# A change to a kernel

A Trainium2 kernel in raw Bass. Each change is traced through the code before it is run; then its result is given, and at the end why.

## The inputs

The reference program's inputs, by name, type and shape:

~~~text
x: float32 [32, 112, 256]
ctx_1024: float32 [32, 375, 256]
L0_attn_norm_w: float32 [256]
L0_attn_norm_b: float32 [256]
L0_attn_qkv_w: float32 [768, 256]
L0_attn_qkv_b: float32 [768]
L0_attn_proj_w: float32 [256, 256]
L0_attn_proj_b: float32 [256]
L0_xattn_w_cq: float32 [256]
L0_xattn_b_cq: float32 []
L0_xattn_w_c: float32 [256]
L0_xattn_b_c: float32 []
L0_xattn_w_q: float32 [256]
L0_xattn_b_q: float32 []
L0_xattn_W_l: float32 [256, 1024]
L0_xattn_b_l: float32 [256]
L0_ffn_gate_w: float32 [8, 256]
L0_ffn_correction_bias: float32 [8]
L0_ffn_Wg: float32 [8, 256, 128]
L0_ffn_Wu: float32 [8, 256, 128]
L0_ffn_Wd: float32 [8, 128, 256]
L0_ffn_Wg_s: float32 [256, 128]
L0_ffn_Wu_s: float32 [256, 128]
L0_ffn_Wd_s: float32 [128, 256]
~~~

## The kernel

This version passes the check below. Parts that the changes do not touch are left out, as marked.

~~~python
from contextlib import ExitStack
import numpy as np
import concourse.bass as bass
from concourse import mybir
F32 = mybir.dt.float32
F32R = mybir.dt.float32r
ALU = mybir.AluOpType
ACT = mybir.ActivationFunctionType
AX = mybir.AxisListType.X
P = 128
STREAMS = 4
LN_EPS = 1e-5
NEXP = 8
EXPERT_SCALE = 2.5
ROUTE_TINY = 1e-20
FFN_TOKENS = 512
FFN_TILES = FFN_TOKENS // P
def f32(ap):
    return ap.bitcast(F32)
def decoder_layer(nc, x, ctx, ctx_t, norm_w, norm_b, qkv_wt, qk_b, v_b, proj_wt, proj_b, w_cq, b_cq, w_c, b_c,
                  w_q, b_q, wl_t, b_l, gate_t, corr, wg, wu, wd, wg_s, wu_s, wd_s, ident_in, tri8_in,
                  tri4_in, diag_in, out):
    B, L, D = x.shape
    S = ctx.shape[1]
    KB = D // P
    I = wg.shape[2]
    G = STREAMS
    NGRP = B // G
    SB = 125
    NSB = S // SB
    SP_ = S + S % 2
    TOK = G * L
    ATT_SCALE = float(1.0 / np.sqrt(L))
    NT = B * L
    NG2 = NT // FFN_TOKENS
    NE = NEXP + 1
    assert D == 256 and I == P and NSB * SB == S and NG2 * FFN_TOKENS == NT and NG2 % 2 == 1
    x2_dram = nc.dram_tensor("x2_scratch", (NT, D), F32, kind="Internal").ap()
    cw_dram = nc.dram_tensor("cw_scratch", (2, NEXP, FFN_TOKENS), F32, kind="Internal").ap()
    def mm3(pe, dst, a_hi, a_lo, b_hi, b_lo, first, last, **kw):
        pe.matmul(dst, a_lo, b_hi, start=first, stop=False, **kw)
        pe.matmul(dst, a_hi, b_lo, start=False, stop=False, **kw)
        return pe.matmul(dst, a_hi, b_hi, start=False, stop=last, **kw)
    outer = ExitStack()
    with outer:
        bank = [outer.enter_context(nc.psum_tensor(f"bank{n}", [P, 512], F32)) for n in range(8)]
        ident = outer.enter_context(nc.sbuf_tensor("ident", [P, P], F32))
        held = outer.enter_context(nc.sbuf_tensor("held", [P, 1 + STREAMS], F32))
        x2_st = outer.enter_context(nc.semaphore("x2_stored"))
        with ExitStack() as c1:
            def sb(name, shape, dt=F32):
                return c1.enter_context(nc.sbuf_tensor(name, shape, dt))
            def sem(name):
                return c1.enter_context(nc.semaphore(name))
            v_bank = bank[4:6]
            m_bank = bank[6]
            ctxf = sb("ctxf", [P, G, NSB, D])
# ... lines 58 to 77 left out
            hh = sb("hh", [L, G, D])
# ... lines 79 to 93 left out
            ctxtf = sb("ctxtf", [P, G, KB, S])
# ... lines 95 to 131 left out
            t_q, q2c_ok, x4_ok, x4_hi_ok, x4_lo_ok = sem("q2c_transposed"), sem("q2c_ready"), sem("x4_ready"), sem("x4_hi_ready"), sem("x4_lo_ready")
            z_mm, x2_ok = sem("z_product"), sem("x2_ready")
            smx_raw, smx2_raw, b_sum_ok = sem("scores_max_raw"), sem("sim_max_raw"), sem("b_sum_ready")
            NSETUP = 15
            x_tiles = x.rearrange("b t d -> t b d")
            x2_tiles = x2_dram.rearrange("(b t) d -> t b d", t=L)
            LN1_STEPS = 10
            block = c1.enter_context(nc.Block())
            @block.sync
            def _(sp):
                sp.dma_start(xt[:, :, :], x_tiles[:, 0:G, :]).then_inc(x_in, 16)
                sp.dma_start(ident[:, :], ident_in).then_inc(w_in, 16)
                sp.dma_start(nw[:, :], norm_w).then_inc(w_in, 16)
                sp.dma_start(nb[:, :], norm_b).then_inc(w_in, 16)
                sp.dma_start(wqkv_f[:, :, :], qkv_wt.rearrange("(k p) n -> p k n", p=P)).then_inc(w_in, 16)
                sp.dma_start(qk_bias0[:, :], qk_b.partition_broadcast(L)).then_inc(w_in, 16)
                sp.dma_start(v_bias0[:, :], v_b).then_inc(w_in, 16)
                sp.dma_start(wp_f[:, :, :], proj_wt.rearrange("(k p) n -> p k n", p=P)).then_inc(w_in, 16)
                sp.dma_start(wl_f[:, :, :], wl_t.rearrange("(k p) n -> p k n", p=P)).then_inc(w_in, 16)
                sp.dma_start(pb_wide[:, :], proj_b.partition_broadcast(L)).then_inc(w_in, 16)
                sp.dma_start(bl_wide[:, :], b_l.partition_broadcast(L)).then_inc(w_in, 16)
                sp.dma_start(wc_wide[:, :], w_c.partition_broadcast(L)).then_inc(w_in, 16)
                sp.dma_start(wcq[:, :], w_cq).then_inc(w_in, 16)
                sp.dma_start(wq[:, :], w_q).then_inc(w_in, 16)
                sp.dma_start(diag[:, :, :], diag_in.partition_broadcast(L)).then_inc(w_in, 16)
                for n, b in enumerate((b_cq, b_c, b_q)):
                    sp.dma_start(b3[:, n:n + 1], b.partition_broadcast(L)).then_inc(w_in, 16)
                def group(i, last):
                    batch = sp.snap(G * i)
                    for j in range(G):
                        if j == 0:
                            sp.wait_ge(cx_lo_ok, G * i)
                            sp.wait_ge(w_in, 16)
                        sp.dma_start(ctxtf[:, j, :, :], ctx_t[bass.ds(batch + j, 1)].rearrange("o (k p) s -> p (o k) s", p=P)).then_inc(cx_in[j], 16)
                        sp.dma_start(ctxf[0:SB, j, :, :], ctx[bass.ds(batch + j, 1)].rearrange("o (k p) d -> p (o k) d", p=SB)).then_inc(cx_in[j], 16)
                    if not last:
                        sp.wait_ge(hh_ok, G * (i + 1))
                        sp.wait_ge(res0_ok, G * (i + 1))
                        sp.wait_ge(w_in, 16)
                        sp.dma_start(xt[:, :, :], x_tiles[:, bass.ds(batch + G, G), :]).then_inc(x_in, 16)
                    sp.wait_ge(x2_ok, G * (i + 1))
                    sp.wait_ge(w_in, 16)
                    sp.dma_start(x2_tiles[:, bass.ds(batch, G), :], x1[:, :, :]).then_inc(x2_st, 16)
                sp.wait_ge(w_split, 2 * (KB + 2))
                sp.wait_ge(bias_mm, 1)
                with sp.Fori(0, NGRP - 1) as i:
                    group(i, False)
                group(NGRP - 1, True)
                sp.wait_ge(x2_st, 16 * NGRP)
            @block.tensor
            def _(pe):
                pe.wait_ge(wide, 1)
# ... lines 184 to 189 left out
                last.then_inc(bias_mm, 1)
                pe.wait_ge(bias_ok, 2)
                pe.wait_ge(w_split, 2 * (KB + 2))
                def group(i):
                    ev = [G * i + j + 1 for j in range(G)]
                    for j in range(G):
                        pe.wait_ge(hh_ok, ev[j])
                        pe.wait_ge(x2_ok, G * i)
                        for k in range(KB):
                            last = pe.transpose(bank[j][:, k * L:(k + 1) * L], hh[:, j, k * P:(k + 1) * P], ident[0:L, 0:L])
                        last.then_inc(t_h, 1)
                    for j in range(G):
                        pe.wait_ge(h_lo_ok, ev[j])
                        for k in range(KB):
# ... lines 204 to 300 left out
                            last = mm3(pe, zb, x4_hi[:, j, k, :], x4_lo[:, j, k, :], wl_hi[:, 3 * KB + k, :],
                                       wl_lo[:, 3 * KB + k, :], False, k == KB - 1)
                        last.then_inc(z_mm, 1)
                with pe.Fori(0, NGRP - 1) as i:
                    group(i)
                group(NGRP - 1)
            @block.scalar
            def _(act):
                def residual(g):
                    act.wait_ge(x_in, 16 * (g + 1))
                    act.wait_ge(ln1_step, LN1_STEPS * (g + 1))
                    act.wait_ge(x1_ok, G * g)
                    for j in range(G):
                        act.activation(res[:, j, :], xt[:, j, :], ACT.Identity, bias=ln1[:, 9, j:j + 1],
                                       scale=ln1[:, 7, j:j + 1]).then_inc(res0_ok, 1)
                def context_hi(i, j):
                    act.wait_ge(cx_in[j], 32 * (i + 1))
                    act.wait_ge(c2q_mm, G * i)
                    act.activation(ctxt_hi[:, j, :, 0:S], ctxtf[:, j, :, :], ACT.Copy)
                    act.activation(ctx_hi[:, j, :, :], ctxf[0:SB, j, :, :], ACT.Copy).then_inc(cx_hi_ok, 1)
                def group(i, last):
                    ev = [G * i + j + 1 for j in range(G)]
                    for j in range(G):
                        act.wait_ge(t_h, ev[j])
                        act.activation(h_hi[:, :, j * L:(j + 1) * L], bank[j][:, 0:KB * L].rearrange("p (k t) -> p k t", k=KB),
                                       ACT.Copy).then_inc(h_hi_ok, 1)
                    context_hi(i, 0)
                    for j in range(G):
                        act.wait_ge(qk_f_ok, ev[j])
                        act.activation(op_hi[j][0:L, :], tmp[j][0:L, :], ACT.Copy).then_inc(qk_hi_ok, 1)
                    for half in range(KB):
                        act.wait_ge(v_mm, KB * i + half + 1)
                        act.activation(v_hi[:, half, :], v_bank[half][:, 0:TOK], ACT.Identity,
                                       bias=v_bias[:, half:half + 1]).then_inc(v_hi_ok, 1)
                    context_hi(i, 1)
                    for j in range(G):
                        act.wait_ge(smx_ok, ev[j])
                        for half in range(KB):
                            n = slice(half * D, (half + 1) * D)
                            e = act.activation(tmp[j][:, n], bank[j][:, n], ACT.Exp, bias=smx[:, j, half:half + 1], scale=ATT_SCALE,
                                               accum_out=ssum[:, j, half:half + 1])
                        e.then_inc(exp_ok, 1)
                    for j in range(G):
                        act.wait_ge(w_f_ok, ev[j])
                        act.activation(op_hi[j][:, :], tmp[j][:, :], ACT.Copy).then_inc(w_hi_ok, 1)
                    context_hi(i, 2)
                    for j in range(G):
                        act.wait_ge(g_mm, ev[j])
                        act.activation(op_hi[j][:, :], bank[j][:, :], ACT.Copy).then_inc(g_hi_ok, 1)
                    context_hi(i, 3)
                    for j in range(G):
                        act.wait_ge(t_c, ev[j])
                        tc = bank[j][:, 0:KB * L].rearrange("p (k t) -> p k t", k=KB)
                        act.activation(ct[:, j, :, :], tc, ACT.Copy).then_inc(ct_ok, 1)
                        act.activation(c_hi[:, j, :, :], tc, ACT.Copy).then_inc(c_hi_ok, 1)
                    for j in range(G):
                        act.wait_ge(ctw_ok, ev[j])
                        act.activation(cw_hi[:, j, :, :], ctw[:, j, :, :], ACT.Copy).then_inc(cw_hi_ok, 1)
                    for j in range(G):
                        act.wait_ge(smx2_ok, ev[j])
                        act.activation(tmp[j][0:L, 0:S], bank[j][0:L, 0:S], ACT.Exp, bias=smx2[:, j:j + 1],
                                       accum_out=ssum2[:, j:j + 1]).then_inc(exp2_ok, 1)
                    for j in range(G):
                        act.wait_ge(t_a, ev[j])
                        act.activation(op_hi[j][0:SB, 0:NSB * L], bank[j][0:SB, 0:NSB * L], ACT.Copy).then_inc(a_hi_ok, 1)
                    act.wait_ge(mneg_ok, i + 1)
                    act.activation(mexp[:, :], m_bank[0:G, 0:L], ACT.Exp, bias=mneg[:, :], accum_out=msum[:, :]).then_inc(mexp_ok, 1)
                    for j in range(G):
                        act.wait_ge(c2q_mm, ev[j])
                        act.activation(tmp[j][0:L, 0:D], bank[j][0:L, 0:D], ACT.Copy).then_inc(c2q_ok, 1)
                    for j in range(G):
                        act.wait_ge(t_x, ev[j])
                        act.activation(op_hi[j][:, 0:2 * KB * L], bank[j][:, 0:2 * KB * L], ACT.Copy).then_inc(x_hi_ok, 1)
                    act.wait_ge(x4_ok, i + 1)
                    act.activation(x4_hi[:, :, :, :], x4[:, :, :, :], ACT.Copy).then_inc(x4_hi_ok, 1)
                    if not last:
                        residual(i + 1)
# ... lines 378 to 383 left out
            def _(pool):
                def ln1_scalars(g):
                    pool.wait_ge(mv1_ok, G * (g + 1))
                    pool.wait_ge(res0_ok, G * g)
                    pool.wait_ge(hh_ok, G * g)
                    mean, var = mv1[:, :, 0], mv1[:, :, 1]
                    row = [ln1[:, n, :] for n in range(10)]
                    done = [0]
                    def step(ins):
                        done[0] += 1
                        ins.then_inc(ln1_step, 1)
                        if done[0] < LN1_STEPS:
                            pool.wait_ge(ln1_step, LN1_STEPS * g + done[0])
                    step(pool.tensor_tensor(row[0], var, eps[:, :], ALU.add))
                    step(pool.tensor_tensor(row[1], row[0], mhalf[:, :], ALU.pow))
                    step(pool.tensor_tensor(row[2], var, row[1], ALU.mult))
                    step(pool.tensor_tensor(row[3], row[2], row[1], ALU.mult))
                    step(pool.tensor_tensor(row[4], row[3], eps[:, :], ALU.add))
                    step(pool.tensor_tensor(row[5], row[4], mhalf[:, :], ALU.pow))
                    step(pool.tensor_tensor(row[6], row[5], row[1], ALU.mult))
                    step(pool.tensor_tensor(row[7], row[1], one[:, :], ALU.add))
                    step(pool.tensor_tensor(row[8], mean, row[1], ALU.mult))
                    step(pool.tensor_tensor(row[9], row[8], mone[:, :], ALU.mult))
                def residual_bias(g):
                    for j in range(G):
                        pool.wait_ge(res0_ok, G * g + j + 1)
                        pool.tensor_tensor(res[:, j, :], res[:, j, :], pb_wide[:, :], ALU.add).then_inc(res_ok, 1)
                def context_lo(i, j):
                    pool.wait_ge(cx_hi_ok, G * i + j + 1)
                    pool.tensor_tensor(ctxt_lo[:, j, :, 0:S], ctxtf[:, j, :, :], f32(ctxt_hi[:, j, :, 0:S]), ALU.subtract)
                    pool.tensor_tensor(ctx_lo[:, j, :, :], ctxf[0:SB, j, :, :], f32(ctx_hi[:, j, :, :]), ALU.subtract).then_inc(cx_lo_ok, 1)
                def group(i, last):
                    ev = [G * i + j + 1 for j in range(G)]
                    for j in range(G):
                        pool.wait_ge(qk_hi_ok, ev[j])
                        pool.tensor_tensor(op_lo[j][0:L, :], tmp[j][0:L, :], f32(op_hi[j][0:L, :]), ALU.subtract).then_inc(qk_lo_ok, 1)
                    context_lo(i, 0)
                    context_lo(i, 1)
                    context_lo(i, 2)
                    context_lo(i, 3)
                    if not last:
                        ln1_scalars(i + 1)
                    for j in range(G):
                        pool.wait_ge(mv2_ok, ev[j])
                        pool.tensor_tensor(r2a[:, j:j + 1], mv2[:, j, 1:2], eps[:, j:j + 1], ALU.add).then_inc(r2a_ok, 1)
                        pool.wait_ge(r2a_ok, ev[j])
                        pool.tensor_tensor(r2[:, j:j + 1], r2a[:, j:j + 1], mhalf[:, j:j + 1], ALU.pow).then_inc(r2_ok, 1)
                    for j in range(G):
                        pool.wait_ge(ct_ok, ev[j])
                        pool.tensor_tensor(pheld[:, j:j + 1], one[:, 0:1], one[:, 0:1], ALU.add)
                        for k in range(KB):
                            w = pool.tensor_scalar(ctw[:, j, k, :], ct[:, j, k, :], wcq[:, k:k + 1], wq[:, k:k + 1], ALU.mult, ALU.add)
                        w.then_inc(ctw_ok, 1)
                    for j in range(G):
                        pool.wait_ge(c_ok, ev[j])
                        pool.tensor_tensor(x1[:, j, :], x1[:, j, :], bl_wide[:, :], ALU.add).then_inc(x1b_ok, 1)
                    if not last:
                        residual_bias(i + 1)
                pool.wait_ge(w_in, 16 * (NSETUP + 2))
                pool.wait_ge(consts, 6)
                ln1_scalars(0)
                residual_bias(0)
# ... lines 446 to 449 left out
            def _(dve):
                def ln1_moments(g):
                    dve.wait_ge(x_in, 16 * (g + 1))
                    dve.wait_ge(ln1_step, LN1_STEPS * g)
                    for j in range(G):
                        dve.bn_stats(st1[:, j, :], xt[:, j, :]).then_inc(st1_ok, 1)
                    dve.wait_ge(st1_ok, G * (g + 1))
                    dve.tensor_copy(held[0:L, 0:1], mhalf[:, 0:1])
                    for j in range(G):
                        dve.bn_aggr(mv1[:, j, :], st1[:, j, :]).then_inc(mv1_ok, 1)
                def normalise_h(g):
                    dve.wait_ge(ln1_step, LN1_STEPS * (g + 1))
                    dve.wait_ge(t_h, G * g)
                    for j in range(G):
                        dve.tensor_scalar(hh[:, j, :], xt[:, j, :], mv1[:, j, 0:1], ln1[:, 6, j:j + 1], ALU.subtract,
                                          ALU.mult).then_inc(hh_ok, 1)
                def group(i, last):
                    ev = [G * i + j + 1 for j in range(G)]
# ... lines 468 to 498 left out
                        dve.wait_ge(g_hi_ok, ev[j])
                        dve.tensor_tensor(op_lo[j][:, :], bank[j][:, :], f32(op_hi[j][:, :]), ALU.subtract).then_inc(g_lo_ok, 1)
                    dve.wait_ge(res_ok, G * (i + 1))
                    dve.wait_ge(x2_st, 16 * i)
                    for j in range(G):
                        dve.wait_ge(ao_mm, ev[j])
                        dve.tensor_tensor(x1[:, j, :], bank[j][0:L, 0:D], res[:, j, :], ALU.add).then_inc(x1_ok, 1)
                        dve.wait_ge(x1_ok, ev[j])
                        dve.bn_stats(st2[:, j, :], x1[:, j, :]).then_inc(st2_ok, 1)
                        dve.wait_ge(st2_ok, ev[j])
# ... lines 509 to 514 left out
                    for j in range(G):
# ... lines 516 to 518 left out
                        dve.wait_ge(c_ok, ev[j])
                        if j:
                            dve.wait_ge(rdot_ok, ev[j - 1])
                        else:
                            dve.wait_ge(rdot_ok, G * i)
                        dve.scalar_tensor_tensor(cwc[:, :], c[:, j, :], 1.0, wc_wide[:, :], ALU.mult, ALU.mult,
                                                 accum_out=rdot[:, j:j + 1]).then_inc(rdot_ok, 1)
                    for j in range(G):
                        dve.wait_ge(cw_hi_ok, ev[j])
# ... lines 528 to 576 left out
                    for j in range(G):
                        dve.wait_ge(z_mm, ev[j])
                        dve.wait_ge(x1b_ok, ev[j])
                        dve.tensor_tensor(x1[:, j, :], bank[j][0:L, 0:D], x1[:, j, :], ALU.add).then_inc(x2_ok, 1)
                dve.memset(mhalf[:, :], -0.5).then_inc(consts, 1)
                dve.memset(eps[:, :], LN_EPS).then_inc(consts, 1)
                dve.memset(one[:, :], 1.0).then_inc(consts, 1)
                dve.memset(mone[:, :], -1.0).then_inc(consts, 1)
                dve.memset(f32(ctxt_hi[:, :, :, S:SP_]), 0.0).then_inc(consts, 1)
                dve.memset(f32(ctxt_lo[:, :, :, S:SP_]), 0.0).then_inc(consts, 1)
                dve.wait_ge(consts, 6)
                ln1_moments(0)
                dve.wait_ge(w_in, 16 * (NSETUP + 2))
                dve.tensor_copy(nb_wide[:, :, :], nb[:, :].unsqueeze(2).to_broadcast([P, KB, L])).then_inc(wide, 1)
                normalise_h(0)
                for k in range(KB):
                    dve.tensor_scalar(wqkv_hi[:, k, :], wqkv_f[:, k, :], nw[:, k:k + 1], None, ALU.mult).then_inc(w_split, 1)
                dve.tensor_copy(wp_hi[:, :, :], wp_f[:, :, :]).then_inc(w_split, 1)
                dve.tensor_copy(wl_hi[:, :, :], wl_f[:, :, :]).then_inc(w_split, 1)
# ... lines 596 to 610 left out
        with ExitStack() as c2:
            def sb(name, shape, dt=F32):
                return c2.enter_context(nc.sbuf_tensor(name, shape, dt))
            def sem(name):
                return c2.enter_context(nc.semaphore(name))
            T = FFN_TILES
            g_bank, u_bank, y_bank, h_bank = bank[0:2], bank[2:4], bank[4:6], bank[6:8]
            ORDER = [NEXP] + list(range(NEXP))
# ... lines 619 to 644 left out
            a_lo = [sb(f"a_lo{b}", [P, FFN_TOKENS], F32R) for b in range(2)]
            wk_in = sem("routing_constants_in")
            wx_in = [sem(f"expert{e}_in") for e in range(NE)]
            x2_in, out_st = sem("x2_in"), sem("out_stored")
            w_hi_ok, w_lo_ok, gate_hi_ok, gate_ok, half_ok = sem("expert_hi"), sem("expert_lo"), sem("gate_hi"), sem("gate_ready"), sem("mhalf_set")
            st3_ok, mv3_ok, r3a_ok, r3_ok, h3_ok = sem("ln3_stats"), sem("ln3_moments"), sem("ln3_var_eps"), sem("ln3_rstd"), sem("h3_ready")
            t_h3, h3_hi_ok, h3_lo_ok = sem("h3_transposed"), sem("h3_hi_ready"), sem("h3_lo_ready")
# ... lines 652 to 658 left out
            ROUTE_STEPS = 23
            block = c2.enter_context(nc.Block())
            @block.sync
            def _(sp):
                def load_x2(g, p):
                    if not (isinstance(g, int) and g < 2):
                        sp.wait_ge(out_st, 16 * (g - 1))
                        sp.wait_ge(x2_in, 16)
                    sp.dma_start(x2t[p][:, :, :], x2_g[:, bass.ds(T * g, T), :]).then_inc(x2_in, 16)
                def spread_cw(g, p):
                    sp.wait_ge(cwt_ok, g + 1)
                    sp.dma_start(cw_dram[p], cwt[:, :]).then_inc(cw_st, 16)
                    sp.wait_ge(cw_st, 16 * (g + 1))
                    sp.dma_start(cw_wide[p][:, :, :], cw_dram[p].partition_broadcast(P)).then_inc(cw_in, 16)
                def store(g, p):
                    sp.wait_ge(out_ok, 2 * (g + 1))
                    sp.wait_ge(x2_in, 16)
                    sp.dma_start(out_g[:, bass.ds(T * g, T), :], x2t[p][:, :, :]).then_inc(out_st, 16)
                load_x2(0, 0)
                sp.dma_start(corr_w[:, :], corr.partition_broadcast(P)).then_inc(wk_in, 16)
                sp.dma_start(tri8[:, :, :], tri8_in.partition_broadcast(P)).then_inc(wk_in, 16)
                sp.dma_start(tri4[:, :, :], tri4_in.partition_broadcast(P)).then_inc(wk_in, 16)
                sp.dma_start(gate_f[:, :, :], gate_t.rearrange("(k p) n -> p k n", p=P)).then_inc(wk_in, 16)
                for e in ORDER:
                    for half, (w, ws) in enumerate(((wg, wg_s), (wu, wu_s))):
                        src = ws if e == NEXP else w[e]
                        sp.dma_start(wgu_f[:, e, half, :, :], src.rearrange("(k p) n -> p k n", p=P)).then_inc(wx_in[e], 16)
                    sp.dma_start(wd_f[:, e, :], wd_s if e == NEXP else wd[e]).then_inc(wx_in[e], 16)
                spread_cw(0, 0)
                with sp.Fori(0, NG2 // 2) as it:
                    for p in range(2):
                        load_x2(2 * it + p + 1, 1 - p)
                        spread_cw(2 * it + p + 1, 1 - p)
                        store(2 * it + p, p)
                store(NG2 - 1, 0)
                sp.wait_ge(out_st, 16 * NG2)
            @block.tensor
            def _(pe):
                def turn_h3(g):
                    pe.wait_ge(h3_ok, T * (g + 1))
                    for k in range(KB):
                        for t in range(T):
# ... lines 701 to 718 left out
                def gate_up(g, p, n):
                    e, b = ORDER[n], (p + n) % 2
                    if n >= 2:
                        pe.wait_ge(af_ok, NE * g + n - 1)
                    if isinstance(g, int) and g == 0:
                        pe.wait_ge(w_lo_ok, n + 1)
                    for half, dst in enumerate((g_bank[b], u_bank[b])):
                        for k in range(KB):
# ... lines 727 to 729 left out
                def down(g, p, n):
                    e, b = ORDER[n], (p + n) % 2
                    pe.wait_ge(a_lo_ok, NE * g + n + 1)
                    if n == 0:
                        pe.wait_ge(out_ok, 2 * g)
                    for t in range(T):
                        s = slice(t * P, (t + 1) * P)
                        last = mm3(pe, y_bank[t // 2][:, (t % 2) * D:(t % 2 + 1) * D], a_hi[b][:, s], a_lo[b][:, s], wd_hi[:, e, :],
                                   wd_lo[:, e, :], n == 0 and t % 2 == 0, n == NE - 1, skip_group_check=True)
                    if n == NE - 1:
                        last.then_inc(y_mm, 1)
                def group(g, p, last):
                    gate_up(g, p, 0)
                    for n in range(1, NE):
                        if n == 3 and not last:
                            pe.wait_ge(lgt_ok, g + 2)
                        gate_up(g, p, n)
                        down(g, p, n - 1)
                        if not last:
                            if n == 1:
                                turn_h3(g + 1)
                            if n == 2:
                                logits(g + 1, 1 - p)
                            if n == 3:
                                turn_logits(g + 1)
                            if n == 5:
                                turn_cw(g + 1)
                    down(g, p, NE - 1)
# ... lines 758 to 770 left out
            def _(act):
                def h3_high(g, p):
                    for k in range(KB):
                        act.wait_ge(t_h3, KB * g + k + 1)
                        act.activation(h3_hi[p][:, k, :], h_bank[k][:, :], ACT.Copy).then_inc(h3_hi_ok, 1)
                def copy_logits(g):
                    act.wait_ge(lg_mm, g + 1)
                    act.activation(lgt[:, :], h_bank[0][0:2 * NEXP, :], ACT.Copy).then_inc(lgt_ok, 1)
                def exp_logits(g):
                    act.wait_ge(lg_ok, g + 1)
                    act.activation(den[:, :, :], lg[:, :, :], ACT.Exp, scale=-1.0).then_inc(eneg_ok, 1)
                def copy_cw(g):
                    act.wait_ge(t_cw, g + 1)
                    act.wait_ge(cw_st, 16 * g)
                    act.activation(cwt[:, :], h_bank[0][0:NEXP, :], ACT.Copy).then_inc(cwt_ok, 1)
                def expert(g, p, n):
                    b = (p + n) % 2
                    act.wait_ge(gu_mm, 2 * (NE * g + n) + 1)
                    act.activation(sg[b][:, :], g_bank[b][:, :], ACT.Silu).then_inc(sg_ok, 1)
                def act_high(g, p, n):
                    b = (p + n) % 2
                    act.wait_ge(af_ok, NE * g + n + 1)
                    act.activation(a_hi[b][:, :], af[b][:, :], ACT.Copy).then_inc(a_hi_ok, 1)
                def group(g, p, last):
                    expert(g, p, 0)
                    for n in range(1, NE):
                        expert(g, p, n)
                        act_high(g, p, n - 1)
                        if not last:
                            if n == 1:
                                h3_high(g + 1, 1 - p)
                            if n == 2:
                                copy_logits(g + 1)
                            if n == 3:
                                exp_logits(g + 1)
                            if n == 5:
                                copy_cw(g + 1)
                    act_high(g, p, NE - 1)
                h3_high(0, 0)
                copy_logits(0)
                exp_logits(0)
                copy_cw(0)
                with act.Fori(0, NG2 // 2) as it:
                    group(2 * it, 0, False)
                    group(2 * it + 1, 1, False)
                group(NG2 - 1, 0, True)
            @block.gpsimd
            def _(pool):
                def rstd(g):
                    pool.wait_ge(mv3_ok, T * (g + 1))
                    pool.wait_ge(h3_ok, T * g)
                    pool.tensor_tensor(r3a[:, :], mv3[:, :, 1], eps2[:, :], ALU.add).then_inc(r3a_ok, 1)
                    pool.wait_ge(r3a_ok, g + 1)
                    pool.tensor_tensor(r3[:, :], r3a[:, :], mhalf2[:, :], ALU.pow).then_inc(r3_ok, 1)
                def expert(g, p, n):
                    b = (p + n) % 2
                    pool.wait_ge(sg_ok, NE * g + n + 1)
                    if n == 1:
                        pool.wait_ge(cw_in, 16 * (g + 1))
                    pool.tensor_tensor(sg[b][:, :], sg[b][:, :], cw_wide[p][:, ORDER[n], :], ALU.mult).then_inc(sgw_ok, 1)
                def group(g, p, last):
                    if not last:
                        rstd(g + 1)
                    for n in range(1, NE):
                        expert(g, p, n)
                pool.wait_ge(half_ok, 2)
                rstd(0)
                with pool.Fori(0, NG2 // 2) as it:
                    group(2 * it, 0, False)
                    group(2 * it + 1, 1, False)
                group(NG2 - 1, 0, True)
            @block.vector
            def _(dve):
                def moments(g, p):
                    dve.wait_ge(x2_in, 16 * (g + 1))
                    dve.wait_ge(r3_ok, g)
                    for t in range(T):
                        dve.bn_stats(st3[:, t, :], x2t[p][:, t, :]).then_inc(st3_ok, 1)
                    dve.wait_ge(st3_ok, T * (g + 1))
                    dve.tensor_copy(held[:, 0:1], mhalf2[:, 0:1])
                    for t in range(T):
                        dve.bn_aggr(mv3[:, t, :], st3[:, t, :]).then_inc(mv3_ok, 1)
                def normalise(g, p):
                    dve.wait_ge(r3_ok, g + 1)
                    dve.wait_ge(mv3_ok, T * (g + 1))
                    dve.wait_ge(t_h3, KB * g)
                    for t in range(T):
                        dve.tensor_scalar(h3[:, t, :], x2t[p][:, t, :], mv3[:, t, 0:1], r3[:, t:t + 1], ALU.subtract,
                                          ALU.mult).then_inc(h3_ok, 1)
                def h3_low(g, p):
                    for k in range(KB):
# ... lines 862 to 868 left out
                def routing(g):
                    done = [0]
                    def step(ins):
                        done[0] += 1
                        ins.then_inc(route, 1)
                        dve.wait_ge(route, ROUTE_STEPS * g + done[0])
                    def pairs(a, n, axis):
                        return a.unsqueeze(axis).to_broadcast([P, T, n, n])
                    dve.wait_ge(eneg_ok, g + 1)
                    if not (isinstance(g, int) and g == 0):
                        dve.wait_ge(t_cw, g)
                    step(dve.tensor_scalar(den[:, :, :], den[:, :, :], 1.0, None, ALU.add))
                    step(dve.reciprocal(score[:, :, :], den[:, :, :]))
# ... lines 882 to 907 left out
                def product(g, p, n):
                    b = (p + n) % 2
                    dve.wait_ge(gu_mm, 2 * (NE * g + n) + 2)
                    if n == 0:
                        dve.wait_ge(sg_ok, NE * g + 1)
                    else:
                        dve.wait_ge(sgw_ok, NEXP * g + n)
                    dve.tensor_tensor(af[b][:, :], u_bank[b][:, :], sg[b][:, :], ALU.mult).then_inc(af_ok, 1)
# ... lines 916 to 919 left out
                def finish(g, p):
                    dve.wait_ge(y_mm, g + 1)
                    for q in range(2):
                        x2q = x2t[p][:, 2 * q:2 * q + 2, :]
                        dve.tensor_tensor(x2q, y_bank[q][:, :].rearrange("p (t d) -> p t d", t=2), x2q, ALU.add).then_inc(out_ok, 1)
                def group(g, p, last):
                    if not last:
                        moments(g + 1, 1 - p)
                    product(g, p, 0)
                    if not last:
                        normalise(g + 1, 1 - p)
                    for n in range(1, NE):
                        product(g, p, n)
                        act_low(g, p, n - 1)
                        if not last:
                            if n == 1:
                                h3_low(g + 1, 1 - p)
                            if n == 3:
                                sum_logits(g + 1)
                            if n == 4:
                                routing(g + 1)
                    act_low(g, p, NE - 1)
                    finish(g, p)
                def split_expert(e):
                    dve.wait_ge(wx_in[e], 48)
                    dve.tensor_copy(wgu_hi[:, e, :, :, :], wgu_f[:, e, :, :, :])
                    dve.tensor_copy(wd_hi[:, e, :], wd_f[:, e, :]).then_inc(w_hi_ok, 1)
                    dve.wait_ge(w_hi_ok, ORDER.index(e) + 1)
                    dve.tensor_tensor(wgu_lo[:, e, :, :, :], wgu_f[:, e, :, :, :], f32(wgu_hi[:, e, :, :, :]), ALU.subtract)
                    dve.tensor_tensor(wd_lo[:, e, :], wd_f[:, e, :], f32(wd_hi[:, e, :]), ALU.subtract).then_inc(w_lo_ok, 1)
                dve.memset(mhalf2[:, :], -0.5).then_inc(half_ok, 1)
                dve.memset(eps2[:, :], LN_EPS).then_inc(half_ok, 1)
                dve.wait_ge(half_ok, 2)
                moments(0, 0)
                dve.wait_ge(wk_in, 64)
                dve.tensor_copy(gate[:, :, 0:NEXP], gate_f[:, :, :]).then_inc(gate_hi_ok, 1)
                dve.wait_ge(gate_hi_ok, 1)
# ... lines 957 to 963 left out
                for e in ORDER[2:]:
                    split_expert(e)
                with dve.Fori(0, NG2 // 2) as it:
                    group(2 * it, 0, False)
                    group(2 * it + 1, 1, False)
                group(NG2 - 1, 0, True)
def kernel(**inputs):
    import concourse.bacc as bacc
    from concourse.bass_utils import run_bass_kernel_spmd
    a = {k: np.asarray(v) for k, v in inputs.items()}
    D = a["x"].shape[2]
    att, xat, ffn = (lambda n, p=p: a[f"L0_{p}_{n}"] for p in ("attn", "xattn", "ffn"))
    def columns(v):
        return v.reshape(-1, P).T
# ... lines 978 to 991 left out
    aps = {k: nc.dram_tensor(f"in_{k}", v.shape, mybir.dt.from_np(v.dtype), kind="ExternalInput").ap() for k, v in arrays.items()}
    out = nc.dram_tensor("out_dram", a["x"].shape, F32, kind="ExternalOutput").ap()
# ... lines 994 to 997 left out
~~~

## The check

Each version is built for the chip and then run in the instruction-level simulator with its race detector on. The run must end, and the outputs must be finite and agree with the reference within bounds. A version can fail by a data race, a semaphore race, a deadlock, NaN or inf, wrong values, a read of memory that it has not written, or a refusal by the build. The simulator fills memory that was never written with NaN and refuses most reads of bytes that still belong to an earlier tile. The race detector takes semaphore waits and drains, with what follows from them, as order. Queue order serves between TensorE's matmuls and transposes, except in the row-tile case below; on another engine it does not order a compute instruction's write after an earlier compute instruction's read, whatever the distance. It also counts as data races, when nothing orders them, two engines on one PSUM bank and 32-partition quadrant, reads included; two matmuls from different row tiles of one tiling mode into one bank and quadrant; and two Pool instructions in which different Q7 cores both read or both write the same 16 partitions, the cores being counted from each operand's start partition. A wait on an engine's compute instruction covers its earlier compute instructions. Most reads of SBUF or PSUM bytes last written under another tensor's name are refused, padding included.

## Change 1, to the kernel above

~~~diff
--- before.py
+++ after.py
@@ -15,6 +15,8 @@
 ROUTE_TINY = 1e-20
 FFN_TOKENS = 512
 FFN_TILES = FFN_TOKENS // P
+def is_first(g):
+    return isinstance(g, int) and g == 0
 def f32(ap):
     return ap.bitcast(F32)
 def decoder_layer(nc, x, ctx, ctx_t, norm_w, norm_b, qkv_wt, qk_b, v_b, proj_wt, proj_b, w_cq, b_cq, w_c, b_c,
@@ -132,7 +134,7 @@
             t_q, q2c_ok, x4_ok, x4_hi_ok, x4_lo_ok = sem("q2c_transposed"), sem("q2c_ready"), sem("x4_ready"), sem("x4_hi_ready"), sem("x4_lo_ready")
             z_mm, x2_ok = sem("z_product"), sem("x2_ready")
             smx_raw, smx2_raw, b_sum_ok = sem("scores_max_raw"), sem("sim_max_raw"), sem("b_sum_ready")
-            NSETUP = 15
+            NSETUP = 17
             x_tiles = x.rearrange("b t d -> t b d")
             x2_tiles = x2_dram.rearrange("(b t) d -> t b d", t=L)
             LN1_STEPS = 10
@@ -156,28 +158,31 @@
                 sp.dma_start(diag[:, :, :], diag_in.partition_broadcast(L)).then_inc(w_in, 16)
                 for n, b in enumerate((b_cq, b_c, b_q)):
                     sp.dma_start(b3[:, n:n + 1], b.partition_broadcast(L)).then_inc(w_in, 16)
+                def load_context(batch, j):
+                    sp.dma_start(ctxtf[:, j, :, :], ctx_t[bass.ds(batch + j, 1)].rearrange("o (k p) s -> p (o k) s", p=P)).then_inc(cx_in[j], 16)
+                    sp.dma_start(ctxf[0:SB, j, :, :], ctx[bass.ds(batch + j, 1)].rearrange("o (k p) d -> p (o k) d", p=SB)).then_inc(cx_in[j], 16)
                 def group(i, last):
                     batch = sp.snap(G * i)
-                    for j in range(G):
-                        if j == 0:
-                            sp.wait_ge(cx_lo_ok, G * i)
-                            sp.wait_ge(w_in, 16)
-                        sp.dma_start(ctxtf[:, j, :, :], ctx_t[bass.ds(batch + j, 1)].rearrange("o (k p) s -> p (o k) s", p=P)).then_inc(cx_in[j], 16)
-                        sp.dma_start(ctxf[0:SB, j, :, :], ctx[bass.ds(batch + j, 1)].rearrange("o (k p) d -> p (o k) d", p=SB)).then_inc(cx_in[j], 16)
                     if not last:
                         sp.wait_ge(hh_ok, G * (i + 1))
                         sp.wait_ge(res0_ok, G * (i + 1))
                         sp.wait_ge(w_in, 16)
                         sp.dma_start(xt[:, :, :], x_tiles[:, bass.ds(batch + G, G), :]).then_inc(x_in, 16)
+                        for j in range(G):
+                            sp.wait_ge(cx_lo_ok, G * i + j + 1)
+                            sp.wait_ge(w_in, 16)
+                            load_context(batch + G, j)
                     sp.wait_ge(x2_ok, G * (i + 1))
                     sp.wait_ge(w_in, 16)
                     sp.dma_start(x2_tiles[:, bass.ds(batch, G), :], x1[:, :, :]).then_inc(x2_st, 16)
                 sp.wait_ge(w_split, 2 * (KB + 2))
                 sp.wait_ge(bias_mm, 1)
+                for j in range(G):
+                    load_context(0, j)
                 with sp.Fori(0, NGRP - 1) as i:
                     group(i, False)
                 group(NGRP - 1, True)
-                sp.wait_ge(x2_st, 16 * NGRP)
+                sp.wait_ge(x2_st, 16 * (NGRP + 1))
             @block.tensor
             def _(pe):
                 pe.wait_ge(wide, 1)
@@ -190,14 +195,16 @@
                 last.then_inc(bias_mm, 1)
                 pe.wait_ge(bias_ok, 2)
                 pe.wait_ge(w_split, 2 * (KB + 2))
-                def group(i):
+                def turn_h(g):
+                    for j in range(G):
+                        if not is_first(g):
+                            pe.wait_ge(x2_ok, G * (g - 1) + j + 1)
+                        pe.wait_ge(hh_ok, G * g + j + 1)
+                        for k in range(KB):
+                            t = pe.transpose(bank[j][:, k * L:(k + 1) * L], hh[:, j, k * P:(k + 1) * P], ident[0:L, 0:L])
+                        t.then_inc(t_h, 1)
+                def group(i, last_group):
                     ev = [G * i + j + 1 for j in range(G)]
-                    for j in range(G):
-                        pe.wait_ge(hh_ok, ev[j])
-                        pe.wait_ge(x2_ok, G * i)
-                        for k in range(KB):
-                            last = pe.transpose(bank[j][:, k * L:(k + 1) * L], hh[:, j, k * P:(k + 1) * P], ident[0:L, 0:L])
-                        last.then_inc(t_h, 1)
                     for j in range(G):
                         pe.wait_ge(h_lo_ok, ev[j])
                         for k in range(KB):
@@ -301,21 +308,24 @@
                             last = mm3(pe, zb, x4_hi[:, j, k, :], x4_lo[:, j, k, :], wl_hi[:, 3 * KB + k, :],
                                        wl_lo[:, 3 * KB + k, :], False, k == KB - 1)
                         last.then_inc(z_mm, 1)
+                    if not last_group:
+                        turn_h(i + 1)
+                turn_h(0)
                 with pe.Fori(0, NGRP - 1) as i:
-                    group(i)
-                group(NGRP - 1)
+                    group(i, False)
+                group(NGRP - 1, True)
             @block.scalar
             def _(act):
                 def residual(g):
                     act.wait_ge(x_in, 16 * (g + 1))
                     act.wait_ge(ln1_step, LN1_STEPS * (g + 1))
-                    act.wait_ge(x1_ok, G * g)
+                    if not is_first(g):
+                        act.wait_ge(x1_ok, G * g)
                     for j in range(G):
                         act.activation(res[:, j, :], xt[:, j, :], ACT.Identity, bias=ln1[:, 9, j:j + 1],
                                        scale=ln1[:, 7, j:j + 1]).then_inc(res0_ok, 1)
                 def context_hi(i, j):
                     act.wait_ge(cx_in[j], 32 * (i + 1))
-                    act.wait_ge(c2q_mm, G * i)
                     act.activation(ctxt_hi[:, j, :, 0:S], ctxtf[:, j, :, :], ACT.Copy)
                     act.activation(ctx_hi[:, j, :, :], ctxf[0:SB, j, :, :], ACT.Copy).then_inc(cx_hi_ok, 1)
                 def group(i, last):
@@ -384,8 +394,9 @@
             def _(pool):
                 def ln1_scalars(g):
                     pool.wait_ge(mv1_ok, G * (g + 1))
-                    pool.wait_ge(res0_ok, G * g)
-                    pool.wait_ge(hh_ok, G * g)
+                    if not is_first(g):
+                        pool.wait_ge(res0_ok, G * g)
+                        pool.wait_ge(hh_ok, G * g)
                     mean, var = mv1[:, :, 0], mv1[:, :, 1]
                     row = [ln1[:, n, :] for n in range(10)]
                     done = [0]
@@ -439,7 +450,7 @@
                         pool.tensor_tensor(x1[:, j, :], x1[:, j, :], bl_wide[:, :], ALU.add).then_inc(x1b_ok, 1)
                     if not last:
                         residual_bias(i + 1)
-                pool.wait_ge(w_in, 16 * (NSETUP + 2))
+                pool.wait_ge(w_in, 16 * (NSETUP))
                 pool.wait_ge(consts, 6)
                 ln1_scalars(0)
                 residual_bias(0)
@@ -450,7 +461,8 @@
             def _(dve):
                 def ln1_moments(g):
                     dve.wait_ge(x_in, 16 * (g + 1))
-                    dve.wait_ge(ln1_step, LN1_STEPS * g)
+                    if not is_first(g):
+                        dve.wait_ge(ln1_step, LN1_STEPS * g)
                     for j in range(G):
                         dve.bn_stats(st1[:, j, :], xt[:, j, :]).then_inc(st1_ok, 1)
                     dve.wait_ge(st1_ok, G * (g + 1))
@@ -459,7 +471,8 @@
                         dve.bn_aggr(mv1[:, j, :], st1[:, j, :]).then_inc(mv1_ok, 1)
                 def normalise_h(g):
                     dve.wait_ge(ln1_step, LN1_STEPS * (g + 1))
-                    dve.wait_ge(t_h, G * g)
+                    if not is_first(g):
+                        dve.wait_ge(t_h, G * g)
                     for j in range(G):
                         dve.tensor_scalar(hh[:, j, :], xt[:, j, :], mv1[:, j, 0:1], ln1[:, 6, j:j + 1], ALU.subtract,
                                           ALU.mult).then_inc(hh_ok, 1)
@@ -499,7 +512,7 @@
                         dve.wait_ge(g_hi_ok, ev[j])
                         dve.tensor_tensor(op_lo[j][:, :], bank[j][:, :], f32(op_hi[j][:, :]), ALU.subtract).then_inc(g_lo_ok, 1)
                     dve.wait_ge(res_ok, G * (i + 1))
-                    dve.wait_ge(x2_st, 16 * i)
+                    dve.wait_ge(x2_st, 16 * (i + 1))
                     for j in range(G):
                         dve.wait_ge(ao_mm, ev[j])
                         dve.tensor_tensor(x1[:, j, :], bank[j][0:L, 0:D], res[:, j, :], ALU.add).then_inc(x1_ok, 1)
@@ -519,8 +532,6 @@
                         dve.wait_ge(c_ok, ev[j])
                         if j:
                             dve.wait_ge(rdot_ok, ev[j - 1])
-                        else:
-                            dve.wait_ge(rdot_ok, G * i)
                         dve.scalar_tensor_tensor(cwc[:, :], c[:, j, :], 1.0, wc_wide[:, :], ALU.mult, ALU.mult,
                                                  accum_out=rdot[:, j:j + 1]).then_inc(rdot_ok, 1)
                     for j in range(G):
@@ -582,11 +593,13 @@
                 dve.memset(eps[:, :], LN_EPS).then_inc(consts, 1)
                 dve.memset(one[:, :], 1.0).then_inc(consts, 1)
                 dve.memset(mone[:, :], -1.0).then_inc(consts, 1)
+                dve.memset(held[:, 0:1], 0.0).then_inc(x2_st, 16)
+                dve.wait_ge(x2_st, 16)
                 dve.memset(f32(ctxt_hi[:, :, :, S:SP_]), 0.0).then_inc(consts, 1)
                 dve.memset(f32(ctxt_lo[:, :, :, S:SP_]), 0.0).then_inc(consts, 1)
                 dve.wait_ge(consts, 6)
                 ln1_moments(0)
-                dve.wait_ge(w_in, 16 * (NSETUP + 2))
+                dve.wait_ge(w_in, 16 * (NSETUP))
                 dve.tensor_copy(nb_wide[:, :, :], nb[:, :].unsqueeze(2).to_broadcast([P, KB, L])).then_inc(wide, 1)
                 normalise_h(0)
                 for k in range(KB):
@@ -661,9 +674,6 @@
             @block.sync
             def _(sp):
                 def load_x2(g, p):
-                    if not (isinstance(g, int) and g < 2):
-                        sp.wait_ge(out_st, 16 * (g - 1))
-                        sp.wait_ge(x2_in, 16)
                     sp.dma_start(x2t[p][:, :, :], x2_g[:, bass.ds(T * g, T), :]).then_inc(x2_in, 16)
                 def spread_cw(g, p):
                     sp.wait_ge(cwt_ok, g + 1)
@@ -675,6 +685,7 @@
                     sp.wait_ge(x2_in, 16)
                     sp.dma_start(out_g[:, bass.ds(T * g, T), :], x2t[p][:, :, :]).then_inc(out_st, 16)
                 load_x2(0, 0)
+                load_x2(1, 1)
                 sp.dma_start(corr_w[:, :], corr.partition_broadcast(P)).then_inc(wk_in, 16)
                 sp.dma_start(tri8[:, :, :], tri8_in.partition_broadcast(P)).then_inc(wk_in, 16)
                 sp.dma_start(tri4[:, :, :], tri4_in.partition_broadcast(P)).then_inc(wk_in, 16)
@@ -685,11 +696,18 @@
                         sp.dma_start(wgu_f[:, e, half, :, :], src.rearrange("(k p) n -> p k n", p=P)).then_inc(wx_in[e], 16)
                     sp.dma_start(wd_f[:, e, :], wd_s if e == NEXP else wd[e]).then_inc(wx_in[e], 16)
                 spread_cw(0, 0)
-                with sp.Fori(0, NG2 // 2) as it:
-                    for p in range(2):
-                        load_x2(2 * it + p + 1, 1 - p)
-                        spread_cw(2 * it + p + 1, 1 - p)
-                        store(2 * it + p, p)
+                def group(g, p, more):
+                    spread_cw(g + 1, 1 - p)
+                    store(g, p)
+                    if more:
+                        sp.wait_ge(out_st, 16 * (g + 1))
+                        sp.wait_ge(x2_in, 16)
+                        load_x2(g + 2, p)
+                with sp.Fori(0, NG2 // 2 - 1) as it:
+                    group(2 * it, 0, True)
+                    group(2 * it + 1, 1, True)
+                group(NG2 - 3, 0, True)
+                group(NG2 - 2, 1, False)
                 store(NG2 - 1, 0)
                 sp.wait_ge(out_st, 16 * NG2)
             @block.tensor
@@ -720,7 +738,7 @@
                     e, b = ORDER[n], (p + n) % 2
                     if n >= 2:
                         pe.wait_ge(af_ok, NE * g + n - 1)
-                    if isinstance(g, int) and g == 0:
+                    if is_first(g):
                         pe.wait_ge(w_lo_ok, n + 1)
                     for half, dst in enumerate((g_bank[b], u_bank[b])):
                         for k in range(KB):
@@ -730,7 +748,7 @@
                 def down(g, p, n):
                     e, b = ORDER[n], (p + n) % 2
                     pe.wait_ge(a_lo_ok, NE * g + n + 1)
-                    if n == 0:
+                    if n == 0 and not is_first(g):
                         pe.wait_ge(out_ok, 2 * g)
                     for t in range(T):
                         s = slice(t * P, (t + 1) * P)
@@ -781,7 +799,8 @@
                     act.activation(den[:, :, :], lg[:, :, :], ACT.Exp, scale=-1.0).then_inc(eneg_ok, 1)
                 def copy_cw(g):
                     act.wait_ge(t_cw, g + 1)
-                    act.wait_ge(cw_st, 16 * g)
+                    if not is_first(g):
+                        act.wait_ge(cw_st, 16 * g)
                     act.activation(cwt[:, :], h_bank[0][0:NEXP, :], ACT.Copy).then_inc(cwt_ok, 1)
                 def expert(g, p, n):
                     b = (p + n) % 2
@@ -818,7 +837,8 @@
             def _(pool):
                 def rstd(g):
                     pool.wait_ge(mv3_ok, T * (g + 1))
-                    pool.wait_ge(h3_ok, T * g)
+                    if not is_first(g):
+                        pool.wait_ge(h3_ok, T * g)
                     pool.tensor_tensor(r3a[:, :], mv3[:, :, 1], eps2[:, :], ALU.add).then_inc(r3a_ok, 1)
                     pool.wait_ge(r3a_ok, g + 1)
                     pool.tensor_tensor(r3[:, :], r3a[:, :], mhalf2[:, :], ALU.pow).then_inc(r3_ok, 1)
@@ -843,7 +863,8 @@
             def _(dve):
                 def moments(g, p):
                     dve.wait_ge(x2_in, 16 * (g + 1))
-                    dve.wait_ge(r3_ok, g)
+                    if not is_first(g):
+                        dve.wait_ge(r3_ok, g)
                     for t in range(T):
                         dve.bn_stats(st3[:, t, :], x2t[p][:, t, :]).then_inc(st3_ok, 1)
                     dve.wait_ge(st3_ok, T * (g + 1))
@@ -853,7 +874,8 @@
                 def normalise(g, p):
                     dve.wait_ge(r3_ok, g + 1)
                     dve.wait_ge(mv3_ok, T * (g + 1))
-                    dve.wait_ge(t_h3, KB * g)
+                    if not is_first(g):
+                        dve.wait_ge(t_h3, KB * g)
                     for t in range(T):
                         dve.tensor_scalar(h3[:, t, :], x2t[p][:, t, :], mv3[:, t, 0:1], r3[:, t:t + 1], ALU.subtract,
                                           ALU.mult).then_inc(h3_ok, 1)
@@ -875,7 +897,7 @@
                     def pairs(a, n, axis):
                         return a.unsqueeze(axis).to_broadcast([P, T, n, n])
                     dve.wait_ge(eneg_ok, g + 1)
-                    if not (isinstance(g, int) and g == 0):
+                    if not is_first(g):
                         dve.wait_ge(t_cw, g)
                     step(dve.tensor_scalar(den[:, :, :], den[:, :, :], 1.0, None, ALU.add))
                     step(dve.reciprocal(score[:, :, :], den[:, :, :]))
~~~

### Trace

1. Hunks in order.
 - `is_first(g)` is a new Python helper.
 - `NSETUP` goes from 15 to 17, and both `NSETUP + 2` waits become `NSETUP` (semaphore `w_in`).
 - SP, phase one: the context loads (`ctxtf`, `ctxf`, `cx_in[j]`) move to a prologue and one group ahead; the final `x2_st` wait grows by 16.
 - PE: `turn_h` is split out and runs at the end of the preceding group, with per-`j` `x2_ok` waits (banks 0 to 3, `hh`, `t_h`).
 - ACT: `residual` skips its wait on group 0; `context_hi` loses `c2q_mm`.
 - Pool and DVE: waits for zero are skipped on group 0; the `rdot_ok` wait at `j == 0` goes.
 - DVE: `held[:, 0:1]` is memset with `.then_inc(x2_st, 16)`, and the group wait becomes `16 * (i + 1)`.
 - SP, phase two: `load_x2` loses its waits, `load_x2(1, 1)` enters the prologue, and later loads follow the stores (`x2t`, `x2_in`, `out_st`).
 - Phase two elsewhere: `is_first` guards on PE, ACT, Pool and DVE.

2. Does 17 match the DMAs on `w_in`? `ident`, `nw`, `nb`, `wqkv_f`, `qk_bias0`, `v_bias0`, `wp_f`, `wl_f`, `pb_wide`, `bl_wide`, `wc_wide`, `wcq`, `wq` and `diag` are 14, and `b3` adds 3. The target was 16*(15+2)=272 and still is 272.

3. Can the early context load overwrite bytes still being read? Group 0 loads come from the prologue; cx_in[j] reaches 32. In group 0, SP waits `cx_lo_ok` ≥ j+1 before loading group 1 into slot j. `context_lo(0, j)` is the Pool reader and it waits `cx_hi_ok`, which ACT raises after its own reads of both buffers. Both printed readers of slot j are therefore done. For a middle i=5 the wait is 20+j+1, which is the same argument. The last group passes `last=True` and loads nothing. ACT's wait for 32*(i+1) cannot be helped by the next pair, because that pair is issued only after `cx_lo_ok`, which follows that wait.

4. Can SP now block itself? In group i it waits for `cx_lo_ok` G*i+4 before storing x1 of group i. DVE waits only for the store of group i-1 before writing x1, and that store was issued in SP's previous trip. The xt load precedes the context loads. No cycle appears in the printed lines.

5. What protects `ctxt_hi` and `ctx_hi` without `act.wait_ge(c2q_mm, G * i)`? In group i-1 ACT already runs `act.wait_ge(c2q_mm, ev[j])` for all j, reaching G*i. In addition, group i begins with `act.wait_ge(t_h, ev[j])`, and the increment comes from PE's `turn_h(i)`, which follows all of PE's group i-1. The removed wait was redundant even for a PE reader later than `c2q_mm`.

6. Is bank j free when `turn_h(g)` writes it? At g=1, j=0 the wait is `x2_ok` ≥ 1, which is DVE's add reading `bank[0]`. At j=3 it is 4. Each transpose touches only its own bank, so DVE may still read bank 3 while PE writes bank 0. PE's instruction order is unchanged: `turn_h(0)`, group 0, `turn_h(1)`, group 1. The final turn comes from the loop's last trip, i=NGRP-2, and the last group makes none. No new cycle with `normalise_h` arises, since it waits for `t_h` of the preceding turn.

7. Does dropping `rdot_ok` ≥ G*i leave `cwc` rewritten unordered? In group i DVE first executes `dve.wait_ge(x1_ok, ev[j])` and `dve.wait_ge(st2_ok, ev[j])`, on its own later instructions. Those waits cover the previous group's `scalar_tensor_tensor` at j=3. It closes.

8. Is `x2_st` sound with a DVE increment mixed in? The memset raises it to 16, and DVE waits for 16, which also orders the later copy into `held`. Group 0 waits 16, already met. Store 0 needs `x2_ok` ≥ 4, from DVE after that wait, so it cannot help meet it. Group 1 waits 32, meaning memset plus store 0; store 1 does not exist yet. The last SP wait, 16*(NGRP+1), counts all stores plus the memset. The Trainium skill's DMA page advises dedicating a semaphore to DMA with value 0 at first use, and this departs from it. The printed lines show no ambiguous wait here, though a builder objection cannot be excluded.

9. The newly skipped first-group waits were all for 0: `x1_ok`, `x2_ok`, `res0_ok`, `hh_ok`, `ln1_step`, `t_h`, `out_ok`, `cw_st`, `h3_ok`, `r3_ok`, `t_h3`. For loop registers the waits remain.

10. Phase two, steady state: is `x2t[p]` reloaded too soon? In `group(g, p, more)` the store of g is issued, then `out_st` ≥ 16*(g+1) is awaited, then g+2 is loaded into p. The store itself follows `out_ok` 2*(g+1), the DVE `finish`. Coverage: the prologue loads 0 and 1; the loop and `group(NG2 - 3, 0, True)` load 2 to NG2-1; `group(NG2 - 2, 1, False)` loads none. With NG2 odd, the parities agree.

11. Are the waits on `x2_in` unambiguous in steady state? `moments(g+1)` waits 16*(g+2) early in DVE's group g. Load g+2 is issued after `finish(g)`, which is later on DVE than that wait. Only loads 0 to g+1 can therefore count for it, so for g ≥ 0 this holds.

12. And the prologue? SP runs `load_x2(0, 0)` and immediately `load_x2(1, 1)`, both `.then_inc(x2_in, 16)`, with no wait between. DVE's `moments(0, 0)` executes `dve.wait_ge(x2_in, 16)`. Previously load 1 came after `spread_cw(0, 0)`, whose `cwt_ok` ≥ 1 depends on tile group 0 having been through DVE, ACT and PE, hence after that wait. Now both DMAs are in flight, with 32 as the total. Does the queue order them? The Trainium skill's DMA page says completion is not FIFO per issuing engine, and that two in-flight DMAs sharing one semaphore can fill the count before the first has landed. For example, 10 increments from load 0 and 6 from load 1 give 16 while part of `x2t[0]` is unwritten. `bn_stats(st3[:, t, :], x2t[p][:, t, :])` then reads it.

13. Does anything else hold DVE back until both land? Before `moments(0, 0)` in this block DVE waits only for `half_ok` ≥ 2, its own memsets. SP has no intervening wait either. The other multi-DMA semaphores are awaited at their totals: `wk_in` 64, `wx_in[e]` 48, `cx_in` 32. This one is awaited at half of what is outstanding, so nothing closes it.

14. The unseen parts of `group`, `routing`, `gate_up`, `logits`, `sum_logits`, `turn_logits`, `turn_cw` and `act_low` do not bear on this wait. Phase one shows no fault in the printed lines. The ambiguous wait at `x2_in` ≥ 16 is present on every schedule, since the second load is unguarded. The unordered read of `x2t[0]` is its consequence. A builder refusal over the 16-step engine increment is a lesser possibility. The forecast is a semaphore race at `moments(0, 0)`.

Verdict before the run: it fails with a semaphore race (chance of passing: 7 in 100).

### Result

The version failed with a semaphore race.

~~~text
SemaphoreRace: DVE (I-4018) waits for semaphore $201 x2_in >= 16, which can be met by SP (I-2102) (incremented it to 16) and also by SP (I-2103) (incremented it to 32): on hardware the wait may pass after either.
~~~

## Trying a fix

Step 12 found it: I-2102 is `load_x2(0, 0)`, I-2103 is `load_x2(1, 1)`, and I-4018 waits in `moments(0, 0)` for half of 32. Each slot `p` needs its own count; this keeps the early second load, which moving it behind `spread_cw(0, 0)` would undo.

~~~diff
--- before.py
+++ after.py
@@ -659,5 +659,5 @@
             wk_in = sem("routing_constants_in")
             wx_in = [sem(f"expert{e}_in") for e in range(NE)]
-            x2_in, out_st = sem("x2_in"), sem("out_stored")
+            x2_in, out_st = [sem(f"x2_in{p}") for p in range(2)], sem("out_stored")
             w_hi_ok, w_lo_ok, gate_hi_ok, gate_ok, half_ok = sem("expert_hi"), sem("expert_lo"), sem("gate_hi"), sem("gate_ready"), sem("mhalf_set")
             st3_ok, mv3_ok, r3a_ok, r3_ok, h3_ok = sem("ln3_stats"), sem("ln3_moments"), sem("ln3_var_eps"), sem("ln3_rstd"), sem("h3_ready")
@@ -675,5 +675,5 @@
             def _(sp):
                 def load_x2(g, p):
-                    sp.dma_start(x2t[p][:, :, :], x2_g[:, bass.ds(T * g, T), :]).then_inc(x2_in, 16)
+                    sp.dma_start(x2t[p][:, :, :], x2_g[:, bass.ds(T * g, T), :]).then_inc(x2_in[p], 16)
                 def spread_cw(g, p):
                     sp.wait_ge(cwt_ok, g + 1)
@@ -683,5 +683,5 @@
                 def store(g, p):
                     sp.wait_ge(out_ok, 2 * (g + 1))
-                    sp.wait_ge(x2_in, 16)
+                    sp.wait_ge(x2_in[p], 16)
                     sp.dma_start(out_g[:, bass.ds(T * g, T), :], x2t[p][:, :, :]).then_inc(out_st, 16)
                 load_x2(0, 0)
@@ -702,5 +702,5 @@
                     if more:
                         sp.wait_ge(out_st, 16 * (g + 1))
-                        sp.wait_ge(x2_in, 16)
+                        sp.wait_ge(x2_in[p], 16)
                         load_x2(g + 2, p)
                 with sp.Fori(0, NG2 // 2 - 1) as it:
@@ -863,5 +863,5 @@
             def _(dve):
                 def moments(g, p):
-                    dve.wait_ge(x2_in, 16 * (g + 1))
+                    dve.wait_ge(x2_in[p], 8 * (g + 2 - p))
                     if not is_first(g):
                         dve.wait_ge(r3_ok, g)
~~~

Slot 0 needs 16, 32, 48 for groups 0, 2, 4, and slot 1 needs 16, 32 for groups 1, 3; `8 * (g + 2 - p)` gives these. Load g+2 follows `finish(g)`, so each slot has one load in flight. The SP waits follow `out_ok`, which follows the counted load. Risks are a use of `x2_in` in a left-out line, the one added semaphore, and a second fault hidden by the first. None is likely. Chance of passing: 88 in 100.

The patched version passed the check.

The pass confirms that `x2_in[0]` and `x2_in[1]`, each with its own count, cure the fault, though the patched version was not run on a chip. The counts in `8 * (g + 2 - p)` fit both slots. Both prologue loads stay in flight together, no order is added between them, and nothing of the change is given up beyond one more semaphore. The forecast's doubt about `x2_in` in left-out lines did not come true.

## Why change 1 failed

A wait for at least a count is safe when every increment it did not count is ordered after the wait, or after the increments it counted. The check applies this rule, and the Trainium skill's DMA page gives the ground for it: completion is not FIFO per issuing engine.

Before the change, load 1 followed `spread_cw(0, 0)`, whose `cwt_ok` wait put it after the first wait in `moments`. With both loads in flight, a chip could be harmed too: `bn_stats` could read stale parts of `x2t[0]`.

The trace in hindsight. Step 12 decided it: it set the two unguarded loads against the wait for 16 and named the old `cwt_ok` protection. One side claim is false, in step 13: "The other multi-DMA semaphores are awaited at their totals". `w_in` reaches 272, yet SP also waits for it at 16; those waits come after `sp.wait_ge(w_split, 2 * (KB + 2))`, and printed DVE code waits for all 272 before raising `w_split`. The finding does not rest on it. The doubts in steps 8 and 14 about the engine's 16-step increment on `x2_st` are settled: the failing version reached the simulator, and the patched version keeps that memset.

To carry over. When a change hoists a DMA load into a prologue so that two loads share one semaphore, check whether a wait for the first load's count can be met by the second; one semaphore per in-flight buffer avoids it.
